# A change to a kernel

A Trainium2 kernel in raw Bass. Each change is traced through the code before it is run; then its result is given, and at the end why.

## The inputs

From the reference program:

~~~python
kernel_name = 'mk_perceiver_d1_seqx_r2_f82b91'
~~~

The reference program's inputs, by name, type and shape:

~~~text
x: float32 [16, 64, 512]
ctx_1024: float32 [16, 1601, 512]
mask_1x1xSxS2_if1: int32 [1, 1, 64, 1601]
L0_xattn_w_q: float32 [512, 512]
L0_xattn_b_q: float32 [512]
L0_xattn_w_k: float32 [512, 512]
L0_xattn_b_k: float32 [512]
L0_xattn_w_v: float32 [512, 512]
L0_xattn_b_v: float32 [512]
L0_xattn_w_o: float32 [512, 512]
L0_xattn_b_o: float32 [512]
L0_attn_wq: float32 [512, 512]
L0_attn_bq: float32 [512]
L0_attn_wk: float32 [512, 512]
L0_attn_bk: float32 [512]
L0_attn_wv: float32 [512, 512]
L0_attn_bv: float32 [512]
L0_attn_wo: float32 [512, 512]
L0_attn_bo: float32 [512]
L0_attn_rot_cos: float32 [2048, 16]
L0_attn_rot_sin: float32 [2048, 16]
L0_ffn_w_gate: float32 [2048, 512]
L0_ffn_w_up: float32 [2048, 512]
L0_ffn_w_down: float32 [512, 2048]
~~~

## The kernel

This version passes the check below. Parts that the changes do not touch are left out, as marked.

~~~python
from contextlib import ExitStack
import numpy as np
import concourse.bass as bass
import concourse.mybir as mybir
P = 128
B, S, D = 16, 64, 512
H, DK = 16, 32
S2 = 1601
FF = 2048
NC = D // DK
FFN_W = FF * D // 128
KC = D // P
ROWS = B * S
RT = ROWS // P
GROUPS = [range(0, RT // 2), range(RT // 2, RT)]
TILE_AT = [2 * (p % 4) + p // 4 for p in range(RT)]
G = D // P
PAIRS = H // 2
CH = -(-S2 // P)
S2P = S2 + S2 % 2
SB = 4
SW = -(-S2P // (2 * SB)) * 2
S2W = SB * SW
HG = G // 2
VW = D // 2
TILE_CHUNKS = [4, 2, 4, 3]
TILES = len(TILE_CHUNKS)
TILE_OFF = [P * sum(TILE_CHUNKS[:j]) for j in range(TILES)]
TILE_COLS = [min(S2P, TILE_OFF[j] + P * TILE_CHUNKS[j]) - TILE_OFF[j] for j in range(TILES)]
TILE_C0 = [sum(TILE_CHUNKS[:j]) for j in range(TILES)]
TILE_END = [TILE_C0[j] + TILE_CHUNKS[j] for j in range(TILES)]
EARLY_V = range(TILE_C0[2], CH)
LATE_V = range(0, TILE_C0[2])
LAST = CH - 1
PAIRED = S2 % P // S * S
SHARED_FILL = 14
def shared_fills_saved(b):
    return (b + 1) // 2
TILE_ORDER = (2, 0, 1, 3)
def keys_of_tile(j):
    return [("k", j, i) for i in range(HG)]
def value_of(c):
    return ("v", max(j for j in range(TILES) if TILE_C0[j] <= c), c)
FILLS = [keys_of_tile(2) + keys_of_tile(0) + [value_of(c) for c in LATE_V] + keys_of_tile(1) + keys_of_tile(3),
         keys_of_tile(2) + keys_of_tile(0)
         + [f for pair in zip(keys_of_tile(1) + keys_of_tile(3), map(value_of, EARLY_V[0:4])) for f in pair]
         + [value_of(c) for c in EARLY_V[4:]]]
FILL_ENGINES = [["act", "act", "act", "act", "act", "dve", "act", "dve", "act", "dve", "act", "dve", "act", "dve"],
                ["act", "act", "act", "act", "act", "act", "dve", "act", "dve", "act", "dve", "dve", "act", "dve", "act"]]
NF = [len(f) for f in FILLS]
ALL_ENGINES = FILL_ENGINES[0] + FILL_ENGINES[1]
ALL_BANKS = [1, 0, 2, 3, 1, 0, 2, 3, 1, 0, 2, 3, 1, 0] + [1, 0, 3, 2, 1, 0, 3, 2, 1, 3, 1, 1, 0, 2, 3]
TILE_LAST = [max(n for n in range(NF[0]) if FILLS[0][n][1] == j) for j in range(TILES)]
assert FILLS[1][SHARED_FILL][0] == "v" and FILLS[1][SHARED_FILL][2] == LAST and FILL_ENGINES[1][SHARED_FILL] == "act"
assert PAIRED == S and S2 == P * LAST + PAIRED + 1
NE = {e: ALL_ENGINES.count(e) for e in ("act", "dve")}
PARTS = (range(0, 8), range(8, CH))
BANK = 512
BIG = 3.0e38
MASKED = 1.0e9
PADDED = 4.0e9
EPS = 1e-5
QSCALE = float(DK) ** -0.5
MAGIC = 1.5 * 2.0 ** 23
F32 = mybir.dt.float32
F32R = mybir.dt.float32r
BF16 = mybir.dt.bfloat16
I32 = mybir.dt.int32
ALU = mybir.AluOpType
ACT = mybir.ActivationFunctionType
AX = mybir.AxisListType
def chunk_rows(c):
    return min(P, S2 - P * c)
class Ring:
    def __init__(self, banks, engines):
        self.banks, self.engines = banks, engines
    def bank(self, n):
        return self.banks[n % len(self.banks)]
    def emptied(self, n):
        return sum(e == self.engines[n] for e in self.engines[:n + 1])
def build(nc, x, ctx, mask, xw_q, xb_q, xw_k, xb_k, xw_v, xb_v, xw_o, xb_o,
          aw_q, ab_q, aw_k, ab_k, aw_v, ab_v, aw_o, ab_o, rot_c, rot_s,
          w_gate, w_up, w_down, out):
    with ExitStack() as whole:
        def sem(name):
            return whole.enter_context(nc.semaphore(name))
        PS = whole.enter_context(nc.psum_tensor("PS", [P, 8, BANK], F32))
        base = -(-nc.sbuf_base // 32) * 32
        size = (nc.sbuf_usable_end - base) // 32 * 32
        whole.enter_context(nc.sbuf_tensor("slab", [P, size], mybir.dt.uint8))
        class Area:
            def __init__(self, start, end=size):
                self.at, self.end = start, end
            def put(self, name, shape, dt=F32):
                n = int(np.prod(shape[1:])) * (2 if dt == BF16 else 4)
                t = nc.alloc_sbuf_tensor_at(name, shape, dt, offset=base + self.at)
                self.at += -(-n // 32) * 32
                assert self.at <= self.end, (name, self.at, self.end)
                return t
        fixed = Area(0)
        ident = fixed.put("ident", [P, P])
        featT_at = fixed.at
        featT = fixed.put("featT", [P, KC, ROWS])
# ... lines 104 to 116 left out
        kT = one.put("kT", [P, G, S2W])
        v_sb = one.put("v_sb", [P, CH, D])
        kT_end = one.at
        nmask = one.put("nmask", [P, S2W])
        any_key = one.put("any_key", [P, 1])
        any_rep = one.put("any_rep", [P, P])
        row_on = one.put("row_on", [P, S])
        q_now = one.put("q_now", [P, 2, HG, S])
        tick = one.put("tick", [P, SB])
        nmax = one.put("nmax", [P, 4, SB])
# ... lines 127 to 133 left out
        turns_at = one.at
        held = 4 * CH * P
        prob = [Area(turns_at + held * (i + 1)).put(f"prob{i}", [P, CH * P]) for i in range(4)]
        probT = [Area(turns_at + held * i).put(f"probT{i}", [P, HG, CH, S]) for i in range(4)]
        after_turns = turns_at + 5 * held
        pre = Area(turns_at, after_turns)
# ... lines 140 to 145 left out
        rest = Area(after_turns)
        x_hi = Area(kT_at + 4 * HG * S2W, kT_end).put("x_hi", [P, RT, KC, P], F32R)
        ends_hi = rest.put("ends_hi", [P, KC, P], F32R)
        ends_at = rest.at
# ... lines 150 to 237 left out
        prob_ready = sem("prob_ready")
        turned = sem("turned")
        laid = {"act": sem("laid_act"), "dve": sem("laid_dve")}
        pv_done = sem("pv_done")
        o_taken = sem("o_taken")
        FB0 = 4
        OB = 3
        PRE_FILLS = [("x", t, 0) for t in range(RT)] + [("q", g, h) for g in range(G) for h in range(2)] + [("ends", 0, 0)]
        pre_ring = Ring([0, 1, 2], ["dve" if f[0] == "x" or f[2] else "act" for f in PRE_FILLS])
        pre_at = {f: n for n, f in enumerate(PRE_FILLS)}
        PRE_E = {e: pre_ring.engines.count(e) for e in ("act", "dve")}
        def order_of(s, n):
            return s * NF[0] + n
        def fill_count(b, s, n):
            return b * sum(NF) + (NF[1] + order_of(s, n) + 1) - shared_fills_saved(b)
        def emptied_at(b, o):
            e = ALL_ENGINES[o]
            before = FILL_ENGINES[1].count(e)
            saved = shared_fills_saved(b) if e == "act" else 0
            return emptied[e], b * NE[e] + (before + sum(x == e for x in ALL_ENGINES[:o + 1])) - saved
        def emptied_count(b, s, n):
            if s < 0:
                return emptied_at(b - 1, order_of(1, n))
            return emptied_at(b, order_of(s, n))
        def bank_of(s, n):
            return FB0 + ALL_BANKS[order_of(s, n)]
        def bank_emptied(b, s, n):
            o = order_of(s, n)
            same = [m for m in range(len(ALL_BANKS)) if ALL_BANKS[m] == ALL_BANKS[o]]
            if same[0] < o:
                return emptied_at(b, max(m for m in same if m < o))
            if same[-1] == order_of(1, SHARED_FILL) and not shares(b - 1):
                same.pop()
            return emptied_at(b - 1, same[-1])
        def shares(b):
            return b % 2 == 1
        def per_batch(b, n, value):
            return b * n + value
        def split_products(pe, psum, pairs, ready=None):
            n = len(pairs)
            for i, (lh, ll, rh, rl) in enumerate(pairs):
                if ready:
                    ready(i)
                pe.matmul(psum, lh, rh, start=(i == 0), stop=False)
                pe.matmul(psum, lh, rl, start=False, stop=False)
                last = pe.matmul(psum, ll, rh, start=False, stop=(i == n - 1))
            return last
        def pe_fill(pe, b, s, n, first=False, part_ready=None):
            kind, j, i = FILLS[s][n]
            if s == 1 and (kind, i) == ("k", 0) and not part_ready:
                ready = 2 * TILE_ORDER.index(j) + 2
                pe.wait_ge(hi_ready, per_batch(b, 2 * TILES, 2 * TILES + ready))
                pe.wait_ge(lo_ready, per_batch(b, 2 * TILES, 2 * TILES + ready))
            if not first or any(ALL_BANKS[order_of(s, m)] == ALL_BANKS[order_of(s, n)] for m in range(n)):
                pe.wait_ge(*bank_emptied(b, s, n))
            bank = bank_of(s, n)
            if kind == "k":
                g = HG * (1 - s) + i
                gs = slice(g * P, (g + 1) * P)
                mm = split_products(pe, PS[:, bank, 0:TILE_COLS[j]], [
                    (wk_hi[:, k, gs], wk_lo[:, k, gs], c_hi[j][:, k, :], c_lo[j][:, k, :]) for k in range(KC)], part_ready)
            elif i == LAST:
                pe.wait_ge(pair_hi_ready, shared_fills_saved(b) + 1)
                pe.wait_ge(pair_lo_ready, shared_fills_saved(b) + 1)
                mm = split_products(pe, PS[:, bank, :], [
                    (pair_hi[:, k, :], pair_lo[:, k, :], wv_hi[:, k, :], wv_lo[:, k, :]) for k in range(KC)])
            else:
                m = chunk_rows(i)
                cs = slice((i - TILE_C0[j]) * P, (i - TILE_C0[j]) * P + m)
                mm = split_products(pe, PS[0:m, bank, :], [
                    (c_hi[j][:, k, cs], c_lo[j][:, k, cs], wv_hi[:, k, :], wv_lo[:, k, :]) for k in range(KC)])
            mm.then_inc(filled, 1)
        def pe_phase(pe, b, s, fills, rows=None):
            def fill(n):
                if fills:
                    pe_fill(pe, b, s, n)
            def keys_emptied(j):
                for m in range(NF[1 - s]):
                    if FILLS[1 - s][m][0:2] == ("k", j):
                        pe.wait_ge(*emptied_count(b, s - 1, m))
            def scores(n):
                if n == 0:
                    pe.wait_ge(q_ready, per_batch(b, 2, s + 1))
                    pe.wait_ge(o_taken, per_batch(b, 2 * HG, HG * s + 1))
                    keys_emptied(0)
                else:
                    pe.wait_ge(capped, per_batch(b, 8 * SB, 4 * SB * s + 4 * n + 1))
                    if n in (1, 2):
                        keys_emptied(n)
                    else:
                        keys_emptied(3)
                for i in range(4):
                    for h in range(HG):
                        rows = slice(DK * i, DK * i + DK)
                        mm = pe.matmul(PS[S * h:S * h + S, i, 0:SW], q_now[rows, s, h, :],
                                       kT[rows, HG * s + h, n * SW:(n + 1) * SW], start=True, stop=True)
                mm.then_inc(qk_done, 1)
            def turn(i):
                pe.wait_ge(prob_ready, per_batch(b, 8, 4 * s + i + 1))
                if i == 0:
                    pe.wait_ge(capped, per_batch(b, 8 * SB, 4 * SB * (s + 1) + 1))
                else:
                    for e in ("act", "dve"):
                        pe.wait_ge(laid[e], per_batch(b, 16, 8 * s + 2 * i))
                for c in [LAST, *range(LAST)]:
                    part = 0 if c in PARTS[0] else 1
                    for h in range(HG):
                        rows = slice(S * h, S * h + S)
                        at = (c - PARTS[part][0]) * S
                        keys = slice(c * P, min((c + 1) * P, S2P))
                        mm = pe.transpose(PS[0:keys.stop - keys.start, 2 * part + h, at:at + S], prob[i][rows, keys],
                                          ident[rows, rows])
                        if c in (PARTS[0][-1], LAST - 1):
                            mm.then_inc(turned, 1)
            def weigh(h):
                if h == 0:
                    for e in ("act", "dve"):
                        pe.wait_ge(laid[e], per_batch(b, 16, 8 * (s + 1)))
                    if s == 0:
                        for phase, chunks in ((-1, EARLY_V[-3:]), (0, LATE_V[-2:])):
                            for m in range(NF[phase]):
                                if FILLS[phase][m][0] == "v" and FILLS[phase][m][2] in chunks:
                                    if FILLS[phase][m][2] < LAST or shares(b - 1):
                                        pe.wait_ge(*emptied_count(b, phase, m))
                        if not shares(b - 1):
                            pe.wait_ge(pair_moved, 16 * ((b + 1) // 2))
                        pe.wait_ge(end_there, 16 * (b + 1))
                g = HG * s + h
                for c in range(CH):
                    m = chunk_rows(c)
                    for i in range(4):
                        mm = pe.matmul(PS[DK * i:DK * i + DK, OB, S * h:S * h + S],
                                       v_sb[0:m, c, P * g + DK * i:P * g + DK * i + DK],
                                       probT[i][0:m, h, c, :], start=(c == 0), stop=(c == CH - 1))
                mm.then_inc(pv_done, 1)
            if rows:
                for n in range(SB):
                    scores(n)
                    rows(n)
                turn(0)
                rows(4, 0)
                turn(1)
                rows(4, 1)
                turn(2)
                rows(5, 0)
                turn(3)
                rows(5, 1)
                weigh(0)
                rows(6, 0)
                weigh(1)
                rows(6, 1)
                return
            for n in range(SB):
                scores(n)
                fill(n)
            fill(4)
            fill(5)
            turn(0)
            fill(6)
            turn(1)
            fill(7)
            turn(2)
            fill(8)
            turn(3)
            fill(9)
            if s == 0:
                fill(10)
                fill(11)
            weigh(0)
            fill(12 - 2 * s)
            weigh(1)
            for n in range(13 - 2 * s, NF[s]):
                if (s, n) != (1, SHARED_FILL) or shares(b):
                    fill(n)
        def copy(eng_name, eng, dst, src):
            if eng_name == "act":
                return eng.activation(dst, src, ACT.Copy)
            return eng.tensor_copy(dst, src)
        def empty_fill(eng_name, eng, b, s, n, first=False):
            if FILL_ENGINES[s][n] != eng_name:
                return
            kind, j, i = FILLS[s][n]
            src = PS[:, bank_of(s, n), :]
            eng.wait_ge(filled, fill_count(b, s, n))
            if kind == "k":
                g = HG * (1 - s) + i
                if n < 2 and not first:
                    eng.wait_ge(pv_done, per_batch(b, 2 * HG, HG * s + 1))
                dst, src = kT[:, g, TILE_OFF[j]:TILE_OFF[j] + TILE_COLS[j]], src[:, 0:TILE_COLS[j]]
                if eng_name == "act":
                    ins = eng.activation(dst, src, ACT.Identity, bias=bk_col[:, g:g + 1])
                else:
                    ins = eng.tensor_scalar(dst, src, bk_col[:, g:g + 1], None, ALU.add)
            else:
                if not first:
                    eng.wait_ge(pv_done, per_batch(b, 2 * HG, 2 * HG * s + 1))
                if i == LAST:
                    if not first:
                        eng.wait_ge(pair_moved, 16 * ((b + 1) // 2))
                    copy(eng_name, eng, v_sb[0:PAIRED, i, :], src[0:PAIRED, :])
                    ins = copy(eng_name, eng, v_pair[P - PAIRED:P, :], src[P - PAIRED:P, :])
                else:
                    ins = copy(eng_name, eng, v_sb[:, i, :], src)
            ins.then_inc(emptied[eng_name], 1)
        def split(eng_name, eng, b, j, first=False):
            for half in range(2):
                ks = slice(half * KC // 2, (half + 1) * KC // 2)
                hi = c_hi[j][:, ks, :]
                if eng_name == "act":
                    if not first:
                        eng.wait_ge(filled, fill_count(b, 0, TILE_LAST[j]))
                    eng.wait_ge(c_loaded[j], per_batch(b, 16, 32))
                    eng.activation(hi, c_raw[j][:, ks, :], ACT.Copy).then_inc(hi_ready, 1)
                else:
                    eng.wait_ge(hi_ready, per_batch(b, 2 * TILES, 2 * TILES + 2 * TILE_ORDER.index(j) + half + 1))
                    eng.tensor_tensor(c_lo[j][:, ks, :], c_raw[j][:, ks, :], hi.bitcast(F32),
                                      ALU.subtract).then_inc(lo_ready, 1)
        def split_pair(eng_name, eng, b):
            n = shared_fills_saved(b) + 1
            if eng_name == "act":
                eng.wait_ge(pair_loaded, 32 * n)
                eng.activation(pair_hi[:, :, :], pair_raw[:, :, :], ACT.Copy).then_inc(pair_hi_ready, 1)
            else:
                eng.wait_ge(pair_hi_ready, n)
                eng.tensor_tensor(pair_lo[:, :, :], pair_raw[:, :, :], pair_hi[:, :, :].bitcast(F32),
                                  ALU.subtract).then_inc(pair_lo_ready, 1)
        def lay(eng_name, eng, b, s, i):
            h = 0 if eng_name == "act" else 1
            for part in range(2):
                cs = PARTS[part]
                eng.wait_ge(turned, per_batch(b, 32, 16 * s + 4 * i + 2 * part + h + 1))
                copy(eng_name, eng, probT[i][:, h, cs[0]:cs[-1] + 1, :].rearrange("p c n -> p (c n)"),
                     PS[:, 2 * part + h, 0:len(cs) * S]).then_inc(laid[eng_name], 1)
        def act_phase(act, b, s, fills, tiles):
            def empty(n):
                if fills:
                    empty_fill("act", act, b, s, n)
            def raise_exp(i):
                act.wait_ge(capped, per_batch(b, 8 * SB, 4 * SB * s + 4 * (SB - 1) + i + 2))
                act.activation(prob[i][:, 0:S2W], prob[i][:, 0:S2W], ACT.Exp, scale=-1.0, bias=nmax[:, i, SB - 1:SB],
                               accum_out=rsum[:, i:i + 1]).then_inc(exp_done, 1)
            empty(0)
            empty(1)
            if tiles and s == 1:
                split("act", act, b, 3)
                if shares(b):
                    split_pair("act", act, b)
            empty(2)
            empty(3)
            raise_exp(0)
            raise_exp(1)
            if not fills:
                lay("act", act, b, s, 0)
                raise_exp(2)
                lay("act", act, b, s, 1)
                raise_exp(3)
                lay("act", act, b, s, 2)
                lay("act", act, b, s, 3)
                return
            empty(4)
            raise_exp(2)
            if s == 1:
                lay("act", act, b, s, 0)
            raise_exp(3)
            if s == 0:
                lay("act", act, b, s, 0)
                empty(6)
            lay("act", act, b, s, 1)
            if tiles and s == 0:
                split("act", act, b, 2)
            lay("act", act, b, s, 2)
            if s == 0:
                empty(8)
            lay("act", act, b, s, 3)
            if tiles and s == 0:
                split("act", act, b, 0)
            if s == 0:
                empty(10)
                empty(12)
                if tiles:
                    split("act", act, b, 1)
            else:
                empty(5)
                empty(7)
                empty(9)
                empty(12)
                if shares(b):
                    empty(SHARED_FILL)
        def copy_q(dve, b, s):
            dve.tensor_tensor(q_now[:, s, :, :], featT[:, HG * s:HG * s + HG, bass.ds(b * S, S)],
                              row_on[:, :].unsqueeze(1).to_broadcast([P, HG, S]), ALU.mult).then_inc(q_ready, 1)
        def dve_phase(dve, b, s, fills, tiles, more, rows=None, moments=None):
            def empty(n):
                if fills:
                    empty_fill("dve", dve, b, s, n)
            def cap(n):
                dve.wait_ge(qk_done, per_batch(b, 2 * SB, SB * s + n + 1))
                if n == 0:
                    dve.wait_ge(pv_done, per_batch(b, 2 * HG, HG * s + 1))
                else:
                    dve.wait_ge(capped, per_batch(b, 8 * SB, 4 * SB * s + 4 * n + 1))
                dve.memset(tick[:, n:n + 1], 0.0)
                keys_of = slice(n * SW, (n + 1) * SW)
                for i in range(4):
                    dve.tensor_tensor_reduce(prob[i][:, keys_of], PS[:, i, 0:SW], nmask[:, keys_of], 1.0,
                                             nmax[:, i, n - 1:n] if n else BIG, ALU.add, ALU.min,
                                             nmax[:, i, n:n + 1]).then_inc(capped, 1)
            def normalise(i):
                dve.wait_ge(exp_done, per_batch(b, 8, 4 * s + i + 1))
                dve.reciprocal(rinv[:, i:i + 1], rsum[:, i:i + 1]).then_inc(rinv_ready, 1)
                dve.wait_ge(rinv_ready, per_batch(b, 8, 4 * s + i + 1))
                dve.tensor_scalar(prob[i][:, 0:S2W], prob[i][:, 0:S2W], rinv[:, i:i + 1], None, ALU.mult).then_inc(prob_ready, 1)
            def take_outputs_of():
                dve.wait_ge(pv_done, per_batch(b, 2 * HG, HG * (s + 1) + 1))
                for h in range(HG):
                    g = HG * s + h
                    dve.tensor_scalar(featT[:, g, bass.ds(b * S, S)], PS[:, OB, S * h:S * h + S],
                                      bv_col[:, g:g + 1], None, ALU.add).then_inc(o_taken, 1)
            for n in range(SB):
                if rows and n == SB - 1:
                    rows(0)
                cap(n)
            normalise(0)
            normalise(1)
            if rows:
                rows(1)
                lay("dve", dve, b, s, 0)
                normalise(2)
                lay("dve", dve, b, s, 1)
                rows(2)
                normalise(3)
                lay("dve", dve, b, s, 2)
                rows(3)
                lay("dve", dve, b, s, 3)
                rows(4)
                rows(5)
                moments()
                take_outputs_of()
# ... lines 576 to 615 left out
        def load_tile(sp, b, j):
            cols = slice(TILE_OFF[j], TILE_OFF[j] + TILE_COLS[j])
            src = ctx[b, :, :, cols] if isinstance(b, int) else \
                ctx[bass.ds(b, 1), :, :, cols].rearrange("o p k c -> p (o k) c")
            sp.dma_start(c_raw[j][:, :, :], src).then_inc(c_loaded[j], 16)
        def load_pair(sp, b):
            for i in range(2):
                sp.dma_start(pair_raw[:, :, i * PAIRED:(i + 1) * PAIRED],
                             ctx[b + i, :, :, P * LAST:P * LAST + PAIRED]).then_inc(pair_loaded, 16)
        def place_last_rows(sp, b):
            if b % 2 == 1:
                sp.dma_start(v_sb[0:PAIRED, LAST, :], v_pair[P - PAIRED:P, :]).then_inc(pair_moved, 16)
            sp.dma_start(v_sb[PAIRED:PAIRED + 1, LAST, :], v_ends[b:b + 1, :]).then_inc(end_there, 16)
        def empty_pre(name, eng, f):
            n = pre_at[f]
            if pre_ring.engines[n] != name:
                return
            src = PS[:, pre_ring.bank(n), :]
            eng.wait_ge(pre_filled, n + 1)
            if f[0] == "ends":
# ... lines 636 to 650 left out
        LN_STEPS = 7
        def layernorm_moments(dve, tiles, ready, src, stat, step):
            for t in tiles:
                ready(t)
                dve.bn_stats(stat[:, t, :], src[:, t, :]).then_inc(step, 1)
        def layernorm_stats(dve, tiles, ready, src, stat, mv, r, step, sqrt_sem):
            layernorm_moments(dve, tiles, ready, src, stat, step)
            layernorm_scale(dve, tiles, stat, mv, r, step, sqrt_sem)
        def layernorm_scale(dve, tiles, stat, mv, r, step, sqrt_sem):
            before, group = tiles[0], tiles[0] // len(tiles)
            n = before + group * LN_STEPS
            ts = slice(before, before + len(tiles))
            n += len(tiles)
            dve.wait_ge(step, n)
            for t in tiles:
# ... lines 666 to 680 left out
        def layernorm_sqrt(act, tiles, r, step, sqrt_sem):
            before, group = tiles[0], tiles[0] // len(tiles)
            ts = slice(before, before + len(tiles))
            act.wait_ge(step, before + group * LN_STEPS + len(tiles) + 2)
            act.activation(r[1][:, ts], r[0][:, ts], ACT.Sqrt).then_inc(sqrt_sem, 1)
        aw_loaded = {n: sem("aw_loaded_" + n) for n in ("xo", "v", "q", "k", "o", "small")}
# ... lines 687 to 701 left out
        turned2, pT2_ready, pv2_done, o2_taken = (sem(n) for n in ("turned2", "pT2_ready", "pv2_done", "o2_taken"))
        raw_loaded = [[sem(f"raw_loaded_{n}{half}") for half in range(2)] for n in ("gate", "up", "down")]
        wpart_ready, wsum_ready, wtot_ready, wmean_step = (
            sem(n) for n in ("wpart_ready", "wsum_ready", "wtot_ready", "wmean_step"))
# ... lines 706 to 711 left out
        SMALL_LOADS = [(bias_rep["xo"], xb_o), (bias_rep["v"], ab_v), (bias_rep["o"], ab_o), (bq_c, ab_q),
                       (bk_c, ab_k), (rc, rot_c), (rs, rot_s)]
        SMALLS = len(SMALL_LOADS)
        v_scratch = nc.dram_tensor("v_scratch", [ROWS, D], F32).ap()
        RAW_WEIGHTS = (w_gate, w_up, w_down)
        LAST_KEYS = range(NC // 2 - 2, NC // 2)
        TAIL = [("y", p, "dve") for p in range(RT)] + [("h", p, "act") for p in GROUPS[0]]
# ... lines 719 to 723 left out
        SHARED = len(TAIL)
        TAIL += [("v", p, "dve") for p in GROUPS[1]]
        TAIL += [("o", p, "act") for p in GROUPS[0]] + [("w", 2, "dve")] + [("z", p, "dve") for p in GROUPS[0]]
        ALONE = len(TAIL)
# ... lines 728 to 742 left out
        TAIL_ENGINES = [f[2] for f in TAIL]
        TAIL_BANKS = [4 + n % 4 if n < SHARED else 6 + n % 2 if n < ALONE else (n - ALONE) % 8
                      for n in range(len(TAIL))]
        at2 = {f[:2]: n for n, f in enumerate(TAIL)}
        KV_READ = fill_count(B - 1, 0, NF[0] - 1)
        VALUES_READ = fill_count(B - 1, 0, max(n for n in range(NF[0]) if FILLS[0][n][0] == "v"))
        STEPS = 2 * PAIRS
        OCT = H // 2
        def emptied2_by(n):
            e = TAIL_ENGINES[n]
            return emptied2[e], sum(x == e for x in TAIL_ENGINES[:n + 1])
        def place(st):
            pair, j = divmod(st, 4)
            u, octet = divmod(pair, 2)
            return u, octet, j
        def rows_of(p):
            return slice(TILE_AT[p] * P, TILE_AT[p] * P + P)
        def half_rows(p):
            return slice(p % 4 * P, p % 4 * P + P)
        def fill2(pe, kind, i, half=None):
            n = at2[(kind, i)]
            bank = PS[:, TAIL_BANKS[n], :]
            if half != 1:
                same = [m for m in range(n) if TAIL_BANKS[m] == TAIL_BANKS[n]]
                if same:
                    pe.wait_ge(*emptied2_by(same[-1]))
                elif TAIL_BANKS[n] >= FB0:
                    pe.wait_ge(*emptied_at(B - 1, max(o for o in range(NF[0]) if FB0 + ALL_BANKS[o] == TAIL_BANKS[n])))
            part = range(KC) if half is None else range(2 * half, 2 * half + 2)
            def chunks4(lhs, rhs):
                for k in part:
                    mm = pe.matmul(bank, lhs(k), rhs(k), start=(k == 0), stop=(k == KC - 1))
                return mm
# ... lines 776 to 781 left out
            elif kind == "h":
                pe.wait_ge(h_ready, i + 1)
                for k in range(KC):
                    mm = pe.transpose(bank[:, k * P:(k + 1) * P], h_sb[:, i, k * P:(k + 1) * P], ident[:, :])
            elif kind == "v":
                if i == 0:
                    pe.wait_ge(aw_loaded["v"], 16)
                if half != 1:
                    pe.wait_ge(*emptied2_by(at2[("h", i)]))
                mm = chunks4(lambda k: featT[:, k, rows_of(i)], lambda k: aw["v"][:, k, :])
# ... lines 792 to 807 left out
            elif kind == "o":
                if i in (GROUPS[0][0], GROUPS[1][0]):
                    pe.wait_ge(o2_taken, STEPS // 2 * (i // 4 + 1))
                for k in range(KC):
                    mm = pe.transpose(bank[:, k * P:(k + 1) * P], o_sb[:, i, k * P:(k + 1) * P], ident[:, :])
            elif kind == "z":
                if i == 0:
                    pe.wait_ge(aw_loaded["o"], 16)
                if half != 1:
                    pe.wait_ge(*emptied2_by(at2[("o", i)]))
                mm = chunks4(lambda k: oT[i // 4][:, k, half_rows(i)], lambda k: aw_out[:, k, :])
# ... lines 819 to 840 left out
            else:
                if i == 0:
                    pe.wait_ge(tern_ready, 12)
                for c in range(FF // P) if half is None else range(8 * half, 8 * half + 8):
                    if c % 8 == 0:
                        pe.wait_ge(*emptied2_by(at2[("g", (i, c // 8))]))
                    mm = pe.matmul(bank, gqT[i % 2][:, c, :], tern_down[:, c * D:(c + 1) * D],
                                   start=(c == 0), stop=(c == FF // P - 1))
            if half != 0:
                mm.then_inc(filled2, 1)
        def pe_tail(pe):
            def self_scores(m):
# ... lines 853 to 858 left out
                for hh in range(OCT):
                    for j in (j0, j0 + 1):
                        for i in range(2):
                            at = ((2 * u + i) * H + OCT * octet + hh) * 4
                            mm = pe.matmul(PS[S * i:S * i + S, j - j0, hh * S:hh * S + S],
                                           q2[DK * j:DK * j + DK, at:at + 4, :].rearrange("p r c -> p (r c)"),
                                           k2[DK * j:DK * j + DK, at:at + 4, :].rearrange("p r c -> p (r c)"),
                                           start=True, stop=True)
                mm.then_inc(s2_done, 1)
            def self_turn(st):
                pe.wait_ge(exp2_done, st + 1)
                if st >= 2:
                    pe.wait_ge(pT2_ready, st - 1)
                src = p2[st % 2][:, :, :].rearrange("p a k -> p (a k)")
                for q in range(4):
                    mm = pe.transpose(PS[:, 2 + st % 2, q * P:(q + 1) * P], src[:, q * P:(q + 1) * P], ident[:, :])
                mm.then_inc(turned2, 1)
            def self_weigh(st):
# ... lines 877 to 887 left out
                for q in range(4):
                    for par in range(2):
                        for i in range(2):
                            keys = slice(S * par, S * par + S)
                            mm = pe.matmul(PS[S * i:S * i + S, 4 + par, q * (DK + 1):(q + 1) * (DK + 1)],
                                           pT2[st % 2][keys, q, S * i:S * i + S],
                                           v2[keys, u, 2 * j + i, 4 * octet + q, :], start=True, stop=True)
                mm.then_inc(pv2_done, 1)
            def attend(u, fills):
# ... lines 897 to 899 left out
                for st in range(first, last + 1):
# ... lines 901 to 905 left out
                    if st != last - 1:
                        h = min(st - first + 1, 7)
                        fill2(pe, *fills[h // 2], h % 2)
            for kind, i, _ in TAIL[RT - 1:SHARED]:
# ... lines 910 to 926 left out
        def act_empty(act, kind, i):
            n = at2[(kind, i)]
            src = PS[:, TAIL_BANKS[n], :]
            act.wait_ge(filled2, n + 1)
            if kind == "h":
# ... lines 932 to 962 left out
        def act_tail(act):
            def sum_weights(i, q):
                act.wait_ge(raw_loaded[i][q // 2], 16)
                dst = terns_of[i][:, q % 3 * FF:(q % 3 + 1) * FF]
                if q == 3:
                    act.wait_ge(wpart_ready, 4 * i + 1)
                act.activation(dst, raw[:, q * FF:(q + 1) * FF], ACT.Abs,
                               accum_out=wpart[:, i, q:q + 1]).then_inc(wpart_ready, 1)
            def attend(u):
                first, last = STEPS // 2 * u, STEPS // 2 * (u + 1) - 1
                for st in range(first, last + 2):
# ... lines 974 to 976 left out
                    if st > first:
                        t = st - 1
                        act.wait_ge(turned2, t + 1)
                        if t >= 2:
                            act.wait_ge(pv2_done, t - 1)
                        act.activation(pT2[t % 2][:, :, :].rearrange("p q c -> p (q c)"), PS[:, 2 + t % 2, :],
                                       ACT.Copy).then_inc(pT2_ready, 1)
                    if st in (2, 3, 4, 5):
                        sum_weights(2, st - 2)
            def round_rows(tiles):
                act.wait_ge(quant_step, 7 + 10 * (tiles[0] // 4))
                for p in tiles:
                    row = h3[:, p, :]
                    act.activation(row, row, ACT.Copy, scale=qs[:, p:p + 1], bias=MAGIC).then_inc(rounded, 1)
# ... lines 991 to 1014 left out
            layernorm_sqrt(act, GROUPS[1], r2, ln3_step, ln3_sqrt)
            for n in range(at2[("gate", (0, 0))], len(TAIL)):
                kind, i, e = TAIL[n]
                if e != "act":
# ... lines 1019 to 1034 left out
        def pool_tail(pool):
# ... lines 1036 to 1040 left out
            pool.memset(v2[:, :, :, :, DK:DK + 1], 1.0).then_inc(v2_ones, 1)
            pool.tensor_copy(ident_b[:, :], ident[:, :]).then_inc(ident_b_ready, 1)
            pool.memset(ones[:, :], 1.0).then_inc(ones_there, 1)
            for i in range(3):
# ... lines 1045 to 1050 left out
                for q in range(4):
                    part = raw[:, q * FF:(q + 1) * FF]
                    pool.tensor_scalar(part, part, wscale[:, i:i + 1], MAGIC, ALU.mult, ALU.add).then_inc(w_scaled, 1)
        def dve_empty(dve, kind, i):
            n = at2[(kind, i)]
            src = PS[:, TAIL_BANKS[n], :]
            if kind == "y":
                dve.wait_ge(xo_added, i + 1)
# ... lines 1059 to 1074 left out
        def dve_tail(dve):
            def total_weights(i):
                dve.wait_ge(wpart_ready, 4 * i + 4)
                dve.tensor_reduce(wsum[:, i:i + 1], wpart[:, i, :], AX.X, ALU.add).then_inc(wsum_ready, 1)
            def mean_weight(i):
                dve_empty(dve, "w", i)
                dve.wait_ge(*emptied2_by(at2[("w", i)]))
                dve.reciprocal(wscale[:, i:i + 1], wmean[:, i:i + 1]).then_inc(wmean_step, 1)
            def ternary(i, q):
                part = slice(q * FF, (q + 1) * FF)
                dve.wait_ge(w_scaled, 4 * i + q + 1)
                dve.tensor_scalar(terns_of[i][:, part], raw[:, part], -MAGIC, 1.0, ALU.add, ALU.min).then_inc(w_taken, 1)
                dve.wait_ge(w_taken, 4 * i + q + 1)
                dve.tensor_scalar(terns_of[i][:, part], terns_of[i][:, part], -1.0, None,
                                  ALU.max).then_inc(tern_ready, 1)
            def added_rows(first):
                return lambda p: dve.wait_ge(*emptied2_by(at2[(first, p)]))
            def normalise2(tiles):
                layernorm_scale(dve, tiles, st2, mv2, r2, ln2_step, ln2_sqrt)
                for p in tiles:
                    dve.tensor_scalar(h_sb[:, p, :], x_res[:, p, :], mv2[:, p, 0:1], r2[4][:, p:p + 1],
                                      ALU.subtract, ALU.mult).then_inc(h_ready, 1)
# ... lines 1097 to 1121 left out
            def take_output2(st):
                u, octet, j = place(st)
                dve.wait_ge(pv2_done, st + 1)
                sums = PS[:, 4:6, 0:4 * (DK + 1)].rearrange("p a (q d) -> p a q d", d=DK + 1)
                rl = rl2[:, st % 2, :].rearrange("p (a q) -> p a q", a=2)
                dve.reciprocal(rl, sums[:, :, :, DK]).then_inc(rl2_ready, 1)
                dve.wait_ge(rl2_ready, st + 1)
                o = o_sb[:, 4 * u + j, OCT * DK * octet:OCT * DK * (octet + 1)].rearrange(
                    "p (q a d) -> p a q d", a=2, d=DK)
                dve.tensor_tensor(o, sums[:, :, :, 0:DK], rl.unsqueeze(3).to_broadcast([P, 2, 4, DK]),
                                  ALU.mult).then_inc(o2_taken, 1)
            def attend(u):
                first, last = STEPS // 2 * u, STEPS // 2 * (u + 1) - 1
                for st in range(first, last + 1):
                    bank = PS[:, st % 2, :].rearrange("p (a k) -> p a k", k=S)
                    dve.wait_ge(s2_done, st // 2 + 1)
                    dve.tensor_reduce(m2[:, st % 2, :], bank, AX.X, ALU.max).then_inc(max2_ready, 1)
# ... lines 1139 to 1161 left out
            def row_peaks(ts):
                dve.wait_ge(h3_ready, ts.stop)
                dve.tensor_reduce(am[:, ts], h3[:, ts, :], AX.X, ALU.max,
                                  apply_absolute_value=True).then_inc(quant_step, 1)
            def row_scales(ts, base):
                dve.wait_ge(quant_step, base + 1)
                dve.tensor_scalar(am[:, ts], am[:, ts], 1e-5, None, ALU.max).then_inc(quant_step, 1)
                dve.wait_ge(quant_step, base + 2)
                dve.reciprocal(qs[:, ts], am[:, ts]).then_inc(quant_step, 1)
                dve.tensor_scalar(dq[:, ts], am[:, ts], 1.0 / 127.0, None, ALU.mult).then_inc(quant_step, 1)
                dve.wait_ge(quant_step, base + 4)
                dve.tensor_scalar(qs[:, ts], qs[:, ts], 127.0, None, ALU.mult).then_inc(quant_step, 1)
                dve.tensor_scalar(dq_gate[:, ts], dq[:, ts], wmean[:, 0:1], None, ALU.mult).then_inc(quant_step, 1)
                dve.tensor_scalar(dq_up[:, ts], dq[:, ts], wmean[:, 1:2], None, ALU.mult).then_inc(quant_step, 1)
                dve.wait_ge(quant_step, base + 7)
            def normalise3(tiles):
                for p in tiles:
                    dve.tensor_scalar(h3[:, p, :], x_res[:, p, :], mv2[:, p, 0:1], r2[4][:, p:p + 1],
                                      ALU.subtract, ALU.mult).then_inc(h3_ready, 1)
            def quantise(tiles):
                for p in tiles:
                    dve.wait_ge(rounded, p + 1)
                    dve.tensor_scalar(hq[p][:, :], h3[:, p, :], -MAGIC, 127.0, ALU.add, ALU.min).then_inc(quantised, 1)
            def quantise_gated(t):
                dve.wait_ge(grounded, 2 * t + 2)
                if t >= 2:
                    dve.wait_ge(filled2, at2[("g", (t - 2, 1))] + 1)
                dve.tensor_scalar(gq[t % 2][:, :], gated[t % 2][:, :], -MAGIC, 127.0, ALU.add,
                                  ALU.min).then_inc(gquantised, 1)
            layernorm_moments(dve, GROUPS[0], added_rows("z"), x_res, st2, ln3_step)
            layernorm_scale(dve, GROUPS[0], st2, mv2, r2, ln3_step, ln3_sqrt)
            normalise3(GROUPS[0])
            row_peaks(slice(0, 4))
            row_scales(slice(0, 4), 0)
            for p in GROUPS[1][0:2]:
                dve_empty(dve, "z", p)
# ... lines 1198 to 1202 left out
            layernorm_scale(dve, GROUPS[1], st2, mv2, r2, ln3_step, ln3_sqrt)
            for n in range(at2[("gate", (0, 0))], len(TAIL)):
                kind, t, e = TAIL[n]
                if e != "dve":
                    continue
                src = PS[:, TAIL_BANKS[n], :]
                if kind == "g":
                    t, m = t
# ... lines 1211 to 1227 left out
                if t == 1:
                    row_peaks(slice(4 + i, 5 + i))
                if t == 3 and i == 1:
                    quantise(GROUPS[1][2:4])
# ... lines 1232 to 1237 left out
                if i == FF // BANK - 1:
# ... lines 1239 to 1255 left out
                    if t == RT - 1:
                        first, second = slice(0, FF // 2), slice(FF // 2, FF)
                        dve.wait_ge(grounded, 2 * t + 1)
                        dve.tensor_scalar(row[:, first], row[:, first], qs2[:, t:t + 1], MAGIC, ALU.mult,
# ... lines 1260 to 1262 left out
                        dve.tensor_scalar(gq[t % 2][:, first], row[:, first], -MAGIC, 127.0, ALU.add,
                                          ALU.min).then_inc(gquantised, 1)
                        dve.wait_ge(half_rounded["act"], 1)
                        dve.tensor_scalar(gq[t % 2][:, second], row[:, second], -MAGIC, 127.0, ALU.add,
                                          ALU.min).then_inc(gquantised, 1)
                    if t == 0:
                        normalise3(GROUPS[1][i:i + 1])
                    if t == 1:
                        row_scales(slice(4, 8), 10)
                    if t == 2:
                        quantise(GROUPS[1][0:2])
        def sync_tail(sp):
# ... lines 1275 to 1285 left out
            sp.wait_ge(o_taken, B * G + 1)
            def load_weights(i, half):
                cols = slice(2 * FF * half, 2 * FF * (half + 1))
                sp.dma_start(raw[:, cols], RAW_WEIGHTS[i][:, cols]).then_inc(raw_loaded[i][half], 16)
            for half in range(2):
                load_weights(0, half)
            sp.wait_ge(filled2, at2[("y", RT - 1)] + 1)
            sp.dma_start(aw_out[:, :, :], aw_o).then_inc(aw_loaded["o"], 16)
# ... lines 1294 to 1296 left out
            def load_values(p):
                u, j = p // 4, p % 4
                sp.wait_ge(v_stored[p % 2], 16 * (p // 2 + 1))
                for par in range(2):
                    sp.dma_start(v2[S * par:S * par + S, u, 2 * j:2 * j + 2, :, 0:DK].rearrange("p i q d -> p (i q) d"),
                                 v_keys[u, par, :, j]).then_inc(v2_loaded[u], 16)
            def store_values(p):
                sp.wait_ge(*emptied2_by(at2[("v", p)]))
                sp.dma_start(v_rows[TILE_AT[p]], vst[p % 2][:, :]).then_inc(v_stored[p % 2], 16)
            for group in GROUPS:
# ... lines 1307 to 1311 left out
                if group[0] == 0:
                    for i in (1, 2):
                        for half in range(2):
                            sp.wait_ge(w_taken, 4 * i - 2 + 2 * half)
                            load_weights(i, half)
            out_rows = out.rearrange("(t p) d -> t p d", p=P)
            for t in range(RT):
# ... lines 1319 to 1323 left out
        def _(sp):
            sp.dma_start(w_raw[0][:, 0:2, :], xw_k[:, 0:2, :]).then_inc(w_first, 16)
            cols = slice(TILE_OFF[2], TILE_OFF[2] + TILE_COLS[2])
            sp.dma_start(c_raw[2][:, 0:2, :], ctx[0, :, 0:2, cols]).then_inc(c_first, 16)
            sp.dma_start(w_raw[0][:, 2:4, :], xw_k[:, 2:4, :]).then_inc(w_loaded[0], 16)
# ... lines 1329 to 1340 left out
            for half in range(2):
                sp.dma_start(nmask[64 * half:64 * half + 64, 0:S2].bitcast(I32), mask).then_inc(mask_loaded, 16)
            sp.wait_ge(ends_padded, 1)
            for k in range(KC):
# ... lines 1345 to 1348 left out
            for b in range(B - 1):
# ... lines 1350 to 1352 left out
                for j in TILE_ORDER:
                    sp.wait_ge(filled, fill_count(b, 0, TILE_LAST[j]))
                    load_tile(sp, b + 1, j)
                sp.wait_ge(pv_done, per_batch(b, 2 * HG, 2 * HG + 1))
                place_last_rows(sp, b + 1)
            sync_tail(sp)
        @block.gpsimd
        def _(pool):
            pool.memset(ident[:, :], 0.0).then_inc(ident_zero, 1)
            pool.wait_ge(ident_zero, 1)
            pool.affine_select(out=ident[:, :], in_=ident[:, :], compare_op=ALU.not_equal, fill=1.0,
# ... lines 1364 to 1366 left out
            pool.memset(nmask[:, S2:S2W], PADDED).then_inc(pads_ready, 1)
            pool.wait_ge(pre_filled, len(PRE_FILLS))
            pool.memset(kT[:, :, S2P:S2W], 0.0)
            for i in range(4):
# ... lines 1371 to 1374 left out
        def _(act):
            def w_high(i, count, dst):
                act.wait_ge(w_loaded[i], count)
                act.activation(dst[:, :, :], w_raw[i][:, :, :], ACT.Copy).then_inc(w_hi_ready, 1)
            def empty(n):
                empty_fill("act", act, -1, 1, n, first=True)
            def xq(*fs):
                for f in fs:
                    empty_pre("act", act, f)
# ... lines 1384 to 1414 left out
            act.wait_ge(pv_done, 1)
            act.activation(row_on[:, :], PS[:, OB, 0:S], ACT.Copy).then_inc(o_taken, 1)
            for b in range(B - 1):
                act_phase(act, b, 0, True, True)
# ... lines 1419 to 1423 left out
        def _(dve):
            def w_low(i, count, dst, hi):
                dve.wait_ge(w_hi_ready, count)
                dve.tensor_tensor(dst[:, :, :], w_raw[i][:, :, :], hi[:, :, :].bitcast(F32),
                                  ALU.subtract).then_inc(w_lo_ready, 1)
            def empty(n):
                empty_fill("dve", dve, -1, 1, n, first=True)
            def xq(*fs):
                for f in fs:
                    empty_pre("dve", dve, f)
            def row_stats(tiles):
                layernorm_stats(dve, tiles, lambda t: dve.wait_ge(x_loaded, 16), x_n, stat, mv, rt_,
                                ln_step, ln_sqrt)
            def normalise_rows(tiles):
                for t in tiles:
                    dve.tensor_scalar(x_n[:, t, :], x_n[:, t, :], mv[:, t, 0:1], rt_[4][:, t:t + 1],
                                      ALU.subtract, ALU.mult).then_inc(x_normed, 1)
            def prepare_mask():
                dve.wait_ge(mask_loaded, 32)
                dve.tensor_scalar(nmask[:, 0:S2], nmask[:, 0:S2].bitcast(I32), 0.0, MASKED, ALU.is_equal,
                                  ALU.mult).then_inc(mask_step, 1)
                dve.wait_ge(mask_step, 1)
                dve.tensor_reduce(any_key[:, :], nmask[:, 0:S2], AX.X, ALU.min).then_inc(mask_step, 1)
                dve.wait_ge(mask_step, 2)
                dve.tensor_scalar(any_key[:, :], any_key[:, :], 0.0, None, ALU.is_equal).then_inc(mask_step, 1)
                dve.wait_ge(mask_step, 3)
                dve.wait_ge(ones_ready, 1)
                dve.tensor_scalar(any_rep[:, :], any_rep[:, :], any_key[:, 0:1], None, ALU.mult).then_inc(capped, 1)
            for half in range(2):
                ks = slice(2 * half, 2 * half + 2)
                dve.wait_ge(w_hi_ready, half + 1)
                dve.tensor_tensor(wk_lo[:, ks, :], w_raw[0][:, ks, :], wk_hi[:, ks, :].bitcast(F32),
                                  ALU.subtract).then_inc(w_lo_ready, 1)
                dve.wait_ge(hi_ready, half + 1)
                dve.tensor_tensor(c_lo[2][:, ks, :], c_raw[2][:, ks, :], c_hi[2][:, ks, :].bitcast(F32),
                                  ALU.subtract).then_inc(lo_ready, 1)
# ... lines 1460 to 1496 left out
        def _(pe):
            def fills(first, last):
                for n in range(first, last + 1):
                    pe_fill(pe, -1, 1, n, first=True)
            def pre_bank(n):
                if n >= 3:
                    e = pre_ring.engines[n - 3]
                    pe.wait_ge(pre_emptied[e], pre_ring.emptied(n - 3))
                return pre_ring.bank(n)
            def turn_rows():
                for t in range(RT):
                    bank = pre_bank(pre_at[("x", t, 0)])
                    pe.wait_ge(x_normed, t + 1)
                    for k in range(KC):
                        mm = pe.transpose(PS[:, bank, k * P:(k + 1) * P], x_n[:, t, k * P:(k + 1) * P], ident[:, :])
                    mm.then_inc(pre_filled, 1)
# ... lines 1513 to 1525 left out
            def half_there(k):
                if k % 2 == 0:
                    for ready in (w_hi_ready, hi_ready, w_lo_ready, lo_ready):
                        pe.wait_ge(ready, k // 2 + 1)
# ... lines 1530 to 1544 left out
            pe.wait_ge(capped, 1)
            pe.matmul(PS[:, OB, 0:S], any_rep[0:S, :], ident[0:S, 0:S], start=True, stop=True).then_inc(pv_done, 1)
            pe.wait_ge(pre_emptied["act"], PRE_E["act"])
            pe.wait_ge(pre_emptied["dve"], PRE_E["dve"])
# ... lines 1549 to 1554 left out
def kernel(**inputs):
# ... lines 1556 to 1558 left out
    def columns(w, k):
        return np.ascontiguousarray(w.T.reshape(k, P, w.shape[0]).transpose(1, 0, 2))
    def by_group(v):
        return np.ascontiguousarray(v.reshape(G, P).T)
    def by_chunk(v):
        return np.ascontiguousarray(np.tile(v.reshape(NC, DK).T, (4, 1)))
    def rows(v):
        return np.ascontiguousarray(np.broadcast_to(v, (P, D)))
    def rotary(r):
        return np.ascontiguousarray(np.tile(np.repeat(r[S], 2), 4).reshape(P, 1))
    ctx = np.zeros((B, P, KC, S2P), a["ctx_1024"].dtype)
    ctx[:, :, :, 0:S2] = a["ctx_1024"].transpose(0, 2, 1).reshape(B, KC, P, S2).transpose(0, 2, 1, 3)
    laid = {
        "x": np.ascontiguousarray(a["x"].reshape(ROWS, D)),
        "ctx": ctx,
        "mask": np.ascontiguousarray(a["mask_1x1xSxS2_if1"].reshape(S, S2)),
        "xw_q": columns(a["L0_xattn_w_q"], KC), "xb_q": by_group(a["L0_xattn_b_q"]),
        "xw_k": columns(a["L0_xattn_w_k"], KC), "xb_k": by_group(a["L0_xattn_b_k"]),
# ... lines 1577 to 1588 left out
    args = [nc.dram_tensor("in_" + n, v.shape, mybir.dt.from_np(v.dtype), kind="ExternalInput").ap()
            for n, v in laid.items()]
    out = nc.dram_tensor("out_rows", (ROWS, D), F32, kind="ExternalOutput").ap()
# ... lines 1592 to 1595 left out
~~~

## The check

Each version is built for the chip and then run in the instruction-level simulator with its race detector on. The run must end, and the outputs must be finite and agree with the reference within bounds. A version can fail by a data race, a semaphore race, a deadlock, NaN or inf, wrong values, a read of memory that it has not written, or a refusal by the build. The simulator fills memory that was never written with NaN and refuses most reads of bytes that still belong to an earlier tile.

## Change 1, to the kernel above

~~~diff
--- before.py
+++ after.py
@@ -54,7 +54,6 @@
 assert FILLS[1][SHARED_FILL][0] == "v" and FILLS[1][SHARED_FILL][2] == LAST and FILL_ENGINES[1][SHARED_FILL] == "act"
 assert PAIRED == S and S2 == P * LAST + PAIRED + 1
 NE = {e: ALL_ENGINES.count(e) for e in ("act", "dve")}
-PARTS = (range(0, 8), range(8, CH))
 BANK = 512
 BIG = 3.0e38
 MASKED = 1.0e9
@@ -340,14 +339,12 @@
                     for e in ("act", "dve"):
                         pe.wait_ge(laid[e], per_batch(b, 16, 8 * s + 2 * i))
                 for c in [LAST, *range(LAST)]:
-                    part = 0 if c in PARTS[0] else 1
-                    for h in range(HG):
-                        rows = slice(S * h, S * h + S)
-                        at = (c - PARTS[part][0]) * S
-                        keys = slice(c * P, min((c + 1) * P, S2P))
-                        mm = pe.transpose(PS[0:keys.stop - keys.start, 2 * part + h, at:at + S], prob[i][rows, keys],
-                                          ident[rows, rows])
-                        if c in (PARTS[0][-1], LAST - 1):
+                    keys = slice(c * P, min((c + 1) * P, S2P))
+                    for j in range(4):
+                        rows = slice(S // 2 * j, S // 2 * (j + 1))
+                        mm = pe.transpose(PS[0:keys.stop - keys.start, j, c * S // 2:(c + 1) * S // 2],
+                                          prob[i][rows, keys], ident[rows, rows])
+                        if c == LAST - 1:
                             mm.then_inc(turned, 1)
             def weigh(h):
                 if h == 0:
@@ -463,11 +460,11 @@
                                   ALU.subtract).then_inc(pair_lo_ready, 1)
         def lay(eng_name, eng, b, s, i):
             h = 0 if eng_name == "act" else 1
-            for part in range(2):
-                cs = PARTS[part]
-                eng.wait_ge(turned, per_batch(b, 32, 16 * s + 4 * i + 2 * part + h + 1))
-                copy(eng_name, eng, probT[i][:, h, cs[0]:cs[-1] + 1, :].rearrange("p c n -> p (c n)"),
-                     PS[:, 2 * part + h, 0:len(cs) * S]).then_inc(laid[eng_name], 1)
+            for half in range(2):
+                j = 2 * h + half
+                eng.wait_ge(turned, per_batch(b, 32, 16 * s + 4 * i + j + 1))
+                copy(eng_name, eng, probT[i][:, h, :, S // 2 * half:S // 2 * (half + 1)],
+                     PS[:, j, 0:CH * S // 2].rearrange("p (c n) -> p c n", n=S // 2)).then_inc(laid[eng_name], 1)
         def act_phase(act, b, s, fills, tiles):
             def empty(n):
                 if fills:
~~~

### Trace

1. The hunks, in order.
   - Hunk 1 drops `PARTS`, whose printed readers were `turn` and `lay`. Both are rewritten.
   - Hunk 2 (`turn`) makes four transposes per chunk from 32-row slices of `prob[i]`, into PSUM banks 0 to 3, columns `c * 32` to `(c + 1) * 32`. `turned` is incremented only at `c == LAST - 1`.
   - Hunk 3 (`lay`) makes two copies per engine, one per bank `j = 2 * h + half`. Each covers 13 * 32 = 416 columns and all 128 partitions, into a 32-wide strip of `probT[i]`. `turned` and `laid` are involved.

2. Shapes and constants. S = 64, CH = 13, LAST = 12, S2P = 1602. SW = ceil(1602 / 8) * 2 = 402. BANK = 512, so 416 columns fit in a bank. `prob[i][rows, keys]` has row starts 0, 32, 64 and 96. `scores` uses the same starts through `slice(DK * i, DK * i + DK)`, and `ident[rows, rows]` is the diagonal 32 x 32 block on the same partitions. The operands are fp32, as is the output. For chunk 12, `keys` is 1536:1602, which is 66 keys, and the output is `PS[0:66, j, 384:416]`.

3. Are the semaphore counts right? PE runs c = 12, 0, 1, ..., 11. At c = 11 it increments for j = 0, 1, 2, 3, so four per turn. A phase gives 16 and a batch 32, matching `per_batch(b, 32, 16 * s + 4 * i + j + 1)`. For i = 0, s = 0, relative to the batch, ACT waits 1 and 2 and DVE waits 3 and 4. For s = 1, i = 3 the last wait is 16 + 12 + 4 = 32. The Trainium skill's TensorE page states that matmuls start and complete in program order, so the increment for j follows every earlier transpose into bank j. `laid` still rises by two per lay on each engine, so `8 * s + 2 * i` and `8 * (s + 1)` hold.

4. Is the data mapping right? Rows 32j..32j+31 with j = 2h + half are 64h + 32half onward, which is query strip `half` of head group h. `lay` writes `probT[i][:, h, :, 32*half:32*half+32]` from bank j viewed as `(c n)` with n = 32. Column 32c + n becomes chunk c, query 32half + n. `weigh` reads `probT[i][0:m, h, c, :]`, so values for keys 0 to m - 1 agree with the former layout.

5. Can two row tiles write one bank at the same time? Row tile j writes only bank j. In `scores`, row tile i writes bank i, and `turn(0)` waits for `capped` from the next phase count, 4 * SB * (s + 1) + 1, the baseline included. For turn i > 0, both `laid` waits stand before any transpose, so ACT's reads of banks 0 and 1 and DVE's of banks 2 and 3 are finished. `weigh(0)` writes bank 3 after both `laid` counts reach 8 * (s + 1). That closes the bank conflict.

6. Does overwriting `prob` race? `probT[i]` lies at `held * i` and `prob[i - 1]` at the same place. The first `lay` copy of turn i waits for at least 4i + 1, which comes after turn i - 1 is complete in PE order. The strips written by ACT (h = 0) and DVE (h = 1) are disjoint, so nothing here is unordered.

7. Which PSUM bytes does `lay` read, and who wrote them? `PS[:, j, 0:CH * S // 2]` reads 128 partitions of columns 0:416. Columns 0:384 come from chunks 0 to 11 with 128 keys each. Columns 384:416 were written by chunk 12 on partitions 0:66 only. Partitions 66..127 must therefore hold something older. Formerly this remnant was at columns 256:320, and `scores` had covered it by writing `PS[S * h:S * h + S, i, 0:SW]`, columns 0:402 on all partitions. Now the remnant runs to 416, so columns 402:416 of partitions 66..127 lie outside what `scores` writes.

8. Did something earlier write columns 402:416? Banks 0, 1 and 2: `pre_ring = Ring([0, 1, 2], ...)`, and `turn_rows` writes `PS[:, bank, k * P:(k + 1) * P]` for k = 0..3, all 512 columns on all partitions, with eight row tiles cycling over three banks. Those banks are covered.
   Bank 3: the printed writers before the first `lay` are `PS[:, OB, 0:S]` with OB = 3 (columns 0:64) and `scores` (0:402). The chunk transposes cover 0:384 everywhere and 384:416 on partitions 0:66. Fills use `FB0 + ALL_BANKS`, banks 4 to 7. `weigh` writes bank 3 columns 0:128, and only later. No printed line writes bank 3, columns 402:416, partitions 66..127. Parts of the PE prologue are left out, but `pre_bank` never yields 3.

9. First trip by hand: b = 0, s = 0, i = 0. DVE `lay` has h = 1. With half = 0 it reads bank 2, which is covered. With half = 1 it waits for `turned` 4, then reads `PS[:, 3, 0:416]`: 62 partitions by 14 columns never written, NaN in the simulator. `tensor_copy` would put them in `probT[0]`, chunk 12, queries 50..63 of the second head group.

10. Is that NaN consumed? `weigh` takes m = `chunk_rows(12)` = 65 partitions, so rows 66 and up stay out of the products. In `prob[i - 1]` coordinates the polluted bytes of `probT[i]` sit at 832 + 768 + 50 = 1650 and above, past S2W = 1608, so `Exp` does not read them. Final values would thus be finite. The fault is the read itself.

11. Weighing. Counts, mapping, ordering and bank use close. The read of bank 3, columns 402:416, partitions 66..127 is certain on every schedule and occurs at DVE's first `lay` in batch 0. The forecast is a failure there as a read of never-written PSUM. A report as NaN on the way is the second possibility, and a pass is likely only if reads of unconsumed bytes are tolerated.

Verdict before the run: it reads memory that it has not written, or goes out of bounds (chance of passing: 13 in 100).

### Result

The version read memory that it had not written, or went out of bounds.

~~~text
RuntimeError: Attempt to read data for psum tensor PS (id: 1) accessed memory that's partially uninitialized
~~~

## Trying a fix

Steps 8 and 9 found this fault: the partially uninitialized PSUM tensor `PS` is bank 3, columns 402:416, partitions 66 to 127, in DVE's first `lay`. A repair can write these bytes once beforehand; the prologue's `OB` matmul already has the operands and the ordering.

~~~diff
--- before.py
+++ after.py
@@ -1541,4 +1541,5 @@
             mm.then_inc(pre_filled, 1)
             pe.wait_ge(capped, 1)
+            pe.matmul(PS[:, OB, SW:SW + S], any_rep[0:S, :], ident[0:S, 0:S], start=True, stop=True)
             pe.matmul(PS[:, OB, 0:S], any_rep[0:S, :], ident[0:S, 0:S], start=True, stop=True).then_inc(pv_done, 1)
             pe.wait_ge(pre_emptied["act"], PRE_E["act"])
~~~

The added matmul writes columns 402:466 of bank 3 on all 128 partitions with finite values, ahead of every `turn`. Both prologue matmuls are complete groups, so the second's start flag disturbs no data. No semaphore count changes. The remaining risk is a fault that the first read hid, such as a race over the strided `probT` strips, or a left-out user of bank 3; both look unlikely. Chance of passing: 87 in 100.

The patched version passed the check.

The run confirms that defining the bytes before `lay` satisfies the check; the patched version was not run on a chip. The copy still takes the same region, and `weigh` never uses the added values, so the patch only quiets the check. It keeps the whole change and adds one prologue matmul. `lay` could instead copy chunk 12 on 66 partitions only.

## Why change 1 failed

The deciding rule is the check's: a copy may not read bytes never written, even if nothing uses them. In the passing kernel chunk 12 sat at (12 - 8) * 64 = 256:320, inside the columns that `scores` fills.

On a chip this read does no harm by the code: `weigh` takes 65 partitions of chunk 12, and the polluted places lie past `S2W` in `prob`. Chip outcome: not run.

The trace in hindsight. The forecast was right. Steps 7 to 9 decided it.

Step 5 is false in "from the next phase count": `4 * SB * (s + 1) + 1` is the closing count of phase s, 16 caps per phase plus one from the prologue. Step 8 is false in "No printed line writes bank 3, columns 402:416": `self_turn` writes bank `2 + st % 2`, 3 for odd `st`, at 384:512, but only in the tail.

Step 8 rested on partly unseen PE prologue lines; step 9 on the unprinted filled branch of `dve_phase`. The patched version passed, which bears out that nothing else in the change failed the check.

The result settles step 11's doubt: the read is refused, although its extra bytes are never consumed.

To carry over. When a change moves a ragged last chunk to other PSUM columns and copies out whole partitions, check that an earlier writer covered those columns on every partition of every bank that is read, or copy only the partitions that were written. Older values in the same tensor, as in `PS` here, pass where never-written bytes are refused.
